# A change to a kernel

A Trainium2 kernel in raw Bass. Each change is traced through the code before it is run; then its result is given, and at the end why.

## The inputs

The reference program's inputs, by name, type and shape:

~~~text
x: float32 [4, 256, 256]
ctx_1024: float32 [4, 256, 128]
g_xattn: float32 [1]
g_ffn: float32 [1]
L0_xattn_in_proj_w: float32 [256, 128]
L0_xattn_conv_w: float32 [256, 4]
L0_xattn_conv_b: float32 [256]
L0_xattn_x_proj_w: float32 [40, 256]
L0_xattn_dt_proj_w: float32 [256, 8]
L0_xattn_dt_proj_b: float32 [256]
L0_xattn_A_log: float32 [256, 16]
L0_xattn_D: float32 [256]
L0_ffn_w_gate: float32 [1024, 256]
L0_ffn_w_up: float32 [1024, 256]
L0_ffn_w_down: float32 [256, 1024]
~~~

## The kernel

This version passes the check below. Parts that the changes do not touch are left out, as marked.

~~~python
import math
from contextlib import ExitStack
import concourse.bass as bass
from concourse import mybir
F32 = mybir.dt.float32
BF16 = mybir.dt.bfloat16
ALU = mybir.AluOpType
ACT = mybir.ActivationFunctionType
AX = mybir.AxisListType
P = 128
B, L, E = 4, 256, 256
DM, DS, DR, DC = 128, 16, 8, 4
I = 1024
HALF = E // P
LC = L // P
NI = I // P
# ... lines 17 to 26 left out
FOLDS = NI.bit_length() - 1
DT0 = 96
class Chain:
    def __init__(self, sem, per_batch):
        self.sem, self.per_batch = sem, per_batch
# ... lines 32 to 34 left out
    def __call__(self, ins):
        self.count += 1
        ins.then_inc(self.sem, 1)
        self.eng.wait_ge(self.sem, self.base + self.count)
    def end(self):
        assert self.count == self.per_batch, (self.count, self.per_batch)
def gated_ssm_ffn(nc, x, ctx_1024, g_xattn, g_ffn, in_proj_w, conv_w, conv_b, x_proj_w, dt_proj_w, dt_proj_b,
                  A_log, D, w_gate, w_up, w_down, ident, hadamard, out):
    stack = ExitStack()
    with stack:
        def sb(name, shape, dt=F32):
            return stack.enter_context(nc.sbuf_tensor(name, shape, dt))
        def sem(name):
            return stack.enter_context(nc.semaphore(name))
# ... lines 49 to 126 left out
        hT = sb("hT", [P, LC, NI, P])
# ... lines 128 to 135 left out
        am2 = sb("am2", [P, LC])
        sc2 = sb("sc2", [P, LC])
        dq2 = sb("dq2", [P, LC])
        tq = ctxs[:].rearrange("p b c d -> p (b c d)")
        q2 = wq[:, 2].rearrange("p (t n) -> p t n", t=LC)
        q2T = sb("q2T", [P, LC, NI, P], BF16)
        ot = sb("ot", [P, LC, E])
        BC, GP, UP = (stack.enter_context(nc.psum_tensor(n, [P, 2 * 512], F32)) for n in ("BC", "GP", "UP"))
        PB, PC = BC[:, 0:512], BC[:, 512:1024]
        PY = stack.enter_context(nc.psum_tensor("PY", [P, 512], F32))
        yg = PY[:].rearrange("p (c e) -> p c e", c=LC)
        X = stack.enter_context(nc.psum_tensor("X", [P, 512], F32))[:]
        bank4, bank5 = GP[:, 0:512], GP[:, 512:1024]
        bank6, bank7 = UP[:, 0:512], UP[:, 512:1024]
        mean1, ve1, nt1 = (UP[:, 8 * i:8 * (i + 1)] for i in range(3))
        wgT = wT[:, 0].rearrange("p (h i) -> p h i", h=HALF)
        wuT = wT[:, 1].rearrange("p (h i) -> p h i", h=HALF)
        wdT = wT[:, 2].rearrange("p (a o) -> p a o", a=NI)
        ld_consts, ld_ctx0, ld_inw, ld_taps, ld_small, ld_ctx, ld_x, ld_had, ld_gate = (
            sem(n) for n in ("ld_consts", "ld_ctx0", "ld_inw", "ld_taps", "ld_small", "ld_ctx", "ld_x", "ld_had",
                             "ld_gate"))
        ld_cb, ld_conv, ld_w = sem("ld_cb"), sem("ld_conv"), [sem(f"ld_w{i}") for i in range(3)]
        zeroed, consts, decay_zeroed = sem("zeroed"), sem("consts"), sem("decay_zeroed")
        pe_setup, act_setup, dve_setup = sem("pe_setup"), sem("act_setup"), sem("dve_setup")
        act_gate, dve_aneg, dve_consts = sem("act_gate"), sem("dve_aneg"), sem("dve_consts")
        dve_stat1, act_r1, dve_r1 = sem("dve_stat1"), sem("act_r1"), sem("dve_r1")
        wabs_done, pe_wsum, dve_winv, pool_wt, dve_wq, pe_wT, dve_wT = (
            sem(n) for n in ("wabs_done", "pe_wsum", "dve_winv", "pool_wt", "dve_wq", "pe_wT", "dve_wT"))
        act_tap, dve_conv, dve_drive = sem("act_tap"), sem("dve_conv"), sem("dve_drive")
        dve_fold = sem("dve_fold")
        pe_B, act_B, act_decay, pool_drive, dve_scan, pe_C, dve_prod, pe_acc = (
            sem(n) for n in ("pe_B", "act_B", "act_decay", "pool_drive", "dve_scan", "pe_C", "dve_prod", "pe_acc"))
        pe_xin, dve_inwk, act_conv, act_u, pe_xdbl, pool_split, act_dtlo, pe_draw = (
            sem(n) for n in ("pe_xin", "dve_inwk", "act_conv", "act_u", "pe_xdbl", "pool_split", "act_dtlo", "pe_draw"))
        act_spread, act_sp, delta_ready, du_ready, act_sz, pe_szT, act_szT, pe_y, dve_x2 = (
            sem(n) for n in ("act_spread", "act_sp", "delta_ready", "du_ready", "act_sz", "pe_szT", "act_szT",
                             "pe_y", "dve_x2"))
        dve_yg = sem("dve_yg")
        pe_drive, pe_BT, act_BT, pe_duT, act_duT = (
# ... lines 175 to 183 stand in the diff
        stored = [sem(f"stored_{t}") for t in range(LC)]
        pool_front_link = Chain(sem("pool_front_link"), 4)
        dve_front_link = Chain(sem("dve_front_link"), 3)
        dve_once = sem("dve_once")
        act_r2_link = Chain(sem("act_r2_link"), 1)
        act_sp_link = Chain(sem("act_sp_link"), 1)
        pool_stage = sem("pool_stage")
        pool_split_link = Chain(sem("pool_split_link"), 2)
        pool_gs, dve_dq = sem("pool_gs"), sem("dve_dq")
        dve_ln_link = Chain(sem("dve_ln_link"), 2)
        pool_ln_link = Chain(sem("pool_ln_link"), 3)
        dve_sc_link = Chain(sem("dve_sc_link"), 2)
        dve_amax = sem("dve_amax")
        act_raw = sem("act_raw")
        low_set = sem("low_set")
        block = stack.enter_context(nc.Block())
        def front_bank(n):
            return bank4 if n < 2 else X
        def BT_part(n):
            return (X if n == 0 else front_bank(n))[:, L:L + LC * DS]
        def duT_bank(n):
            return bank4 if n == 1 else X
        def dt_bank(n):
            return bank5 if n < 2 else X
        def gateT_bank(k):
            return bank6 if k == 0 else X
        def tokens_bank(f):
            return bank6 if f == 0 else X
        def drive_bank(h):
            return (PB, bank7)[h]
        def ffn_bank(f, t):
            return (GP, UP)[t] if f == B - 1 else GP
        def transform_bank(f, t):
            if f < B - 2:
                return GP
            return BC if (f, t) in ((B - 2, 1), (B - 1, 0)) else UP
        def q2_bank(f, t):
            if f < B - 2:
                return bank6
            return X if (f, t) == (B - 1, 1) else PY[:]
        def drives_before(m):
            return m - DVE_DRIVES
        def du_of(n, eng, ops):
            if n >= 2:
                eng.wait_ge(pe_duT, n - 1)
            eng.wait_ge(delta_ready, n + 1)
            ops.tensor_tensor(du[:, n % 2], delta[:, n % 2], u[:, n % 3], ALU.mult).then_inc(du_ready, 1)
        def softplus_tail(n, eng, ops, link, part):
            if part == 0:
                link.begin(eng, n - 1)
                eng.wait_ge(act_sp, n + 1)
                link(ops.tensor_scalar(spm[:], spe[:], 1.0, 1.0, ALU.mult, ALU.add))
                link(ops.tensor_scalar(spm[:], spm[:], 1.0, -1.0, ALU.mult, ALU.add))
                link(ops.tensor_tensor(spm[:], spm[:], spe[:], ALU.subtract))
            if part == 1:
                if n >= 2:
                    eng.wait_ge(act_decay, STEPS * (n - 1))
                link(ops.tensor_tensor(spl[:], spl[:], spm[:], ALU.subtract))
                ops.tensor_tensor(delta[:, n % 2], spl[:], spr[:], ALU.add).then_inc(delta_ready, 1)
            if part == 2:
                du_of(n, eng, ops)
                link.end()
        @block.sync
        def _(sp):
            cr = tiles(ctx_1024)
            sp.dma_start(ctxs[:, 0], cr[:, 0:LC]).then_inc(ld_ctx0, 16)
            sp.dma_start(inw[:], in_proj_w.rearrange("(h p) d -> p h d", p=P)).then_inc(ld_inw, 16)
            with nc.allow_non_contiguous_dma(reason="one value per partition"):
                sp.dma_start(cb[:], conv_b.rearrange("(h p) -> p h", p=P)).then_inc(ld_cb, 16)
            sp.dma_start(xpw[:], x_proj_w).then_inc(ld_small, 16)
            sp.wait_ge(zeroed, 1)
            sp.dma_start(dtw[:, :, DT0:DT0 + DR], dt_proj_w.rearrange("(h p) r -> p h r", p=P)).then_inc(ld_small, 16)
            with nc.allow_non_contiguous_dma(reason="one value per partition"):
                for dst, src in ((dtb, dt_proj_b), (dskip, D)):
                    sp.dma_start(dst[:], src.rearrange("(h p) -> p h", p=P)).then_inc(ld_conv, 16)
            sp.dma_start(ctxs[:, 1:B].rearrange("p b c d -> p (b c) d"), cr[:, LC:B * LC]).then_inc(ld_ctx, 16)
            sp.dma_start(wnat[:, 0].rearrange("p (a h) -> p a h", a=NI),
                         w_gate.rearrange("(a p) h -> p a h", p=P)).then_inc(ld_w[0], 16)
            sp.dma_start(xs[:].rearrange("p b c d -> p (b c) d"), tiles(x)).then_inc(ld_x, 16)
            sp.dma_start(wnat[:, 1].rearrange("p (a h) -> p a h", a=NI),
                         w_up.rearrange("(a p) h -> p a h", p=P)).then_inc(ld_w[1], 16)
# ... lines 265 to 274 stand in the diff
        def _(pe):
            def setup():
                pe.wait_ge(ld_consts, 16)
                pe.wait_ge(ld_ctx0, 16)
                for c in range(LC):
                    last = nc.tensor.transpose(bank4[:, P * c:P * (c + 1)], ctxs[:, 0, c], id32[:])
                last.then_inc(pe_setup, 1)
                pe.wait_ge(ld_inw, 16)
                for h in range(HALF):
                    last = nc.tensor.transpose(bank5[:, P * h:P * (h + 1)], inw[:, h], id32[:])
                last.then_inc(pe_setup, 1)
            def setup_x_dbl():
                pe.wait_ge(ld_small, 16 * 2)
                for h in range(HALF):
                    last = nc.tensor.transpose(PY[:, P * h:P * h + DR + 2 * DS], xpw[:, P * h:P * (h + 1)],
                                               id32[0:DR + 2 * DS, 0:DR + 2 * DS])
                last.then_inc(pe_setup, 1)
            def setup_dt():
                pe.wait_ge(ld_small, 16 * 2)
                for h in range(HALF):
                    last = nc.tensor.transpose(PB[0:DT0 + DR, P * h:P * (h + 1)], dtw[:, h], id32[:])
                last.then_inc(pe_setup, 1)
            def setup_in_proj():
                pe.wait_ge(dve_inwk, 2)
                for k in range(DC):
                    for h in range(HALF):
                        last = nc.tensor.transpose(UP[:, E * k + P * h:E * k + P * (h + 1)], inwk[:, k, h], id32[:])
                last.then_inc(pe_setup, 1)
            def first_in_proj():
                pe.wait_ge(dve_setup, 2)
                for h in range(HALF):
                    last = nc.tensor.matmul(bank4[:, L * h:L * (h + 1)], inw0T[:, P * h:P * (h + 1)], ctxT[:, 0, :],
                                            start=True, stop=True)
                last.then_inc(pe_xin, 1)
            def setup_late():
                pe.wait_ge(ld_ctx, 16)
                pe.wait_ge(act_setup, 1)
                for b in range(1, B):
                    for c in range(LC):
                        at = (b - 1) * L + P * c
# ... lines 315 to 328 left out
            def drive_rows(m, h):
# ... lines 330 to 332 left out
                elif h == 0:
# ... lines 334 to 351 left out
            def du_T(n):
# ... lines 353 to 355 left out
                elif n == 1:
# ... lines 357 to 359 left out
                elif n == 2:
                    pe.wait_ge(act_conv, 2)
                else:
                    pe.wait_ge(act_qT, 2)
# ... lines 364 to 404 left out
            def in_proj(n, h):
                if h > 0:
                    pass
                elif n == 1:
# ... lines 409 to 412 left out
                elif n == 2:
# ... lines 414 to 436 left out
            def dt_proj(n):
# ... lines 438 to 440 left out
                elif n == 1:
# ... lines 442 to 450 left out
            def gate_T(k):
# ... lines 452 to 454 left out
                elif k + 1 < B:
                    pe.wait_ge(act_spread, k + 2)
                else:
                    pe.wait_ge(act_duT, B)
                    pe.wait_ge(act_qT, k - 1)
# ... lines 460 to 464 left out
            def tokens_T(f):
                pe.wait_ge(rounded, f + 1)
                if f == 0:
                    pe.wait_ge(dve_wT, 6)
                elif f + 1 < B:
                    pe.wait_ge(act_szT, f + 2)
                else:
                    pe.wait_ge(act_szT, B)
                    pe.wait_ge(act_qT, B - 1)
# ... lines 474 to 477 left out
                last.then_inc(pe_qT, 1)
            def gate(f, t):
                if f < B - 1:
                    pe.wait_ge(act_qT, f + 1)
                else:
                    pe.wait_ge(dve_qT, 1)
# ... lines 484 to 486 left out
                elif f < B - 1 and t == 0:
                    pe.wait_ge(act_tq, LC * f)
                elif f < B - 1:
                    pe.wait_ge(act_sg, LC * f + 1)
                elif t == 0:
# ... lines 492 to 494 left out
                tokens_by(f, t, wgT, pe_gate)
            def up(f, t):
                if f == B - 1:
                    pe.wait_ge(act_sg, LC * f + t + 1)
                elif t == 0:
                    pe.wait_ge(act_sg, LC * f + 2)
                else:
                    pe.wait_ge(dve_mul, LC * f + 1)
                tokens_by(f, t, wuT, pe_up)
            def tokens_by(f, t, w, done):
                for i in range(2):
                    for h in range(HALF):
                        last = nc.tensor.matmul(ffn_bank(f, t)[:, 512 * i:512 * (i + 1)], qT[:, h, P * t:P * (t + 1)],
                                                w[:, h, 512 * i:512 * (i + 1)],
                                                start=(h == 0), stop=(h == HALF - 1))
                last.then_inc(done, 1)
            def inter_T(f, t):
                if f < B - 1:
                    pe.wait_ge(pool_fold, LC * f + t + 1)
                else:
                    pe.wait_ge(dve_fold, FOLDS * (t + 1))
                if t == 1:
                    pe.wait_ge(act_tp, LC * f + 1)
                    if f < B - 2:
                        pe.wait_ge(act_tq, LC * f + 1)
                elif f < B - 1:
                    pe.wait_ge(dve_mul, LC * f + 2)
                for a in range(NI):
                    last = nc.tensor.transpose(GP[:, P * a:P * (a + 1)], fold[:, t, P * a:P * (a + 1)], id32[:])
                last.then_inc(pe_tp, 1)
            def hadamard_mm(f, t):
                pe.wait_ge(act_tp, LC * f + t + 1)
                if f == t == 0:
                    pe.wait_ge(ld_had, 16)
                if f == B - 2:
                    pe.wait_ge(dve_scan, HALF * B * STEPS)
                    if t == 0:
                        pe.wait_ge(dve_out, LC * (B - 2))
                    else:
                        pe.wait_ge(dve_prod, B * STEPS)
                elif (f, t) == (B - 1, 0):
                    pe.wait_ge(act_tq, LC * f)
                elif f == B - 1:
                    pe.wait_ge(dve_mul, LC * f + 2)
                dst = transform_bank(f, t)
                for a in range(NI):
                    last = nc.tensor.matmul(dst[:, P * a:P * (a + 1)], hT[:, t, a, :], had[:], start=True, stop=True)
# ... lines 542 to 553 stand in the diff
                else:
                    pe.wait_ge(dve_qT, 1)
                for a in range(NI):
                    last = nc.tensor.transpose(q2_bank(f, t).bitcast(BF16)[:, P * a:P * (a + 1)],
                                               q2[:, t, P * a:P * (a + 1)], id16[:])
# ... lines 559 to 565 stand in the diff
                    last = nc.tensor.matmul(q2_bank(f, t)[:, 0:E], q2T[:, t, a, :], wdT[:, a, :],
                                            start=(a == 0), stop=(a == NI - 1))
                last.then_inc(pe_dn, 1)
            def weight_sum():
                pe.wait_ge(wabs_done, 3)
                pe.wait_ge(act_szT, 1)
                nc.tensor.matmul(bank6[:, 0:3], onesf[:], wsum[:], start=True, stop=True).then_inc(pe_wsum, 1)
            def weight_T(i):
                m, part = divmod(i, 2)
                pe.wait_ge(dve_wq, m + 1)
                if i == 0:
                    pe.wait_ge(dve_winv, 1)
                if i >= 2:
                    pe.wait_ge(dve_wT, i - 1)
                if i == 1:
                    pe.wait_ge(act_spread, 2)
                bk = (bank6 if i % 2 == 0 else bank5).bitcast(BF16)
                for k in range(8):
                    if m < 2:
                        blk = wq[:, m].rearrange("p (a h c) -> p h a c", a=NI, h=HALF)[:, part, k, :]
                    else:
                        a, oh = 4 * part + k // 2, k % 2
                        blk = wq[:, m].rearrange("p (o a c) -> p o a c", o=HALF, a=NI)[:, oh, a, :]
                    last = nc.tensor.transpose(bk[:, P * k:P * (k + 1)], blk, id16[:])
                last.then_inc(pe_wT, 1)
            setup()
            first_in_proj()
            setup_x_dbl()
            setup_dt()
            setup_in_proj()
            setup_late()
            x_dbl(0)
            dt_proj(0)
            first_B_T()
            B_rows(0)
            in_proj(1, 0)
            du_T(0)
            B_rows(1)
            C_rows(0)
# ... lines 605 to 675 left out
            drive_rows(14, 0)
            drive_rows(14, 1)
            C_rows(13)
            gate(0, 1)
            drive_rows(15, 0)
            drive_rows(15, 1)
            up(0, 0)
            C_rows(14)
            up(0, 1)
            drive_rows(16, 0)
            drive_rows(16, 1)
            accumulate(12)
            C_rows(15)
            drive_rows(17, 0)
            accumulate(13)
            drive_rows(17, 1)
            accumulate(14)
            dt_proj(3)
            drive_rows(18, 0)
            C_rows(16)
            accumulate(15)
            C_rows(17)
            drive_rows(18, 1)
            accumulate(16)
            inter_T(0, 0)
            drive_rows(19, 0)
            C_rows(18)
            drive_rows(19, 1)
            drive_rows(20, 0)
            hadamard_mm(0, 0)
            drive_rows(20, 1)
            accumulate(17)
            inter_T(0, 1)
            drive_rows(21, 0)
            C_rows(19)
            gate_T(2)
            C_rows(20)
            drive_rows(21, 1)
            hadamard_mm(0, 1)
# ... lines 715 to 721 stand in the diff
            du_T(3)
            gate(1, 0)
            drive_rows(23, 0)
            drive_rows(23, 1)
            gate(1, 1)
            accumulate(20)
            drive_rows(24, 0)
            up(1, 0)
            drive_rows(24, 1)
            C_rows(22)
# ... lines 732 to 738 stand in the diff
            drive_rows(25, 1)
            accumulate(23)
            gate_T(3)
            C_rows(24)
            down(0, 1)
            drive_rows(26, 0)
            C_rows(25)
            drive_rows(26, 1)
            drive_rows(27, 0)
            inter_T(1, 0)
            hadamard_mm(1, 0)
            drive_rows(27, 1)
            C_rows(26)
            accumulate(24)
            inter_T(1, 1)
# ... lines 754 to 760 stand in the diff
            tokens_T(2)
            drive_rows(29, 0)
            gate(2, 0)
            drive_rows(29, 1)
            C_rows(28)
            gate(2, 1)
            drive_rows(30, 0)
            up(2, 0)
            drive_rows(30, 1)
            down(1, 0)
            drive_rows(31, 0)
            up(2, 1)
# ... lines 773 to 779 stand in the diff
            down(1, 1)
            C_rows(31)
            accumulate(30)
            accumulate(31)
            inter_T(2, 0)
            hadamard_mm(2, 0)
            inter_T(2, 1)
            hadamard_mm(2, 1)
            q2_T(2, 0)
            tokens_T(3)
            gate(3, 0)
            down(2, 0)
            up(3, 0)
            gate(3, 1)
            up(3, 1)
            inter_T(3, 0)
            q2_T(2, 1)
            hadamard_mm(3, 0)
            inter_T(3, 1)
            down(2, 1)
            hadamard_mm(3, 1)
            q2_T(3, 0)
            down(3, 0)
            q2_T(3, 1)
            down(3, 1)
        @block.scalar
        def _(act):
            def setup_loads():
                act.dma_start(id32[:], ident).then_inc(ld_consts, 16)
                act.dma_start(cw[:], conv_w.rearrange("(h p) k -> p h k", p=P)).then_inc(ld_taps, 16)
                act.dma_start(gates[:, 0:1], g_xattn.partition_broadcast(P)).then_inc(ld_gate, 16)
                act.dma_start(gates[:, 1:2], g_ffn.partition_broadcast(P)).then_inc(ld_gate, 16)
                act.dma_start(alog[:], A_log.rearrange("(h p) n -> p h n", p=P)).then_inc(ld_gate, 16)
            def first_tap():
                act.wait_ge(consts, 1)
                act.wait_ge(ld_taps, 16)
                act.wait_ge(ld_cb, 16)
                act.wait_ge(pe_xin, 1)
                for h in range(HALF):
# ... lines 819 to 821 left out
            def xpw_out():
                act.wait_ge(pe_setup, 3)
                xp = PY[:, 0:HALF * P].rearrange("p (h k) -> p h k", h=HALF)
                nc.scalar.copy(xpwT[:, :, 0:DT0].rearrange("p h (i k) -> p h i k", i=3),
                               xp[:, :, DR:DR + 2 * DS].unsqueeze(2).to_broadcast([P, HALF, 3, 2 * DS]))
                nc.scalar.copy(xpwT[:, :, DT0:DT0 + DR], xp[:, :, 0:DR]).then_inc(act_setup, 1)
            def dtw_out():
                act.wait_ge(pe_setup, 4)
                nc.scalar.copy(dtwT[DT0:DT0 + DR, :], PB[DT0:DT0 + DR, 0:E]).then_inc(act_setup, 1)
# ... lines 831 to 838 left out
            def inw_out():
                act.wait_ge(pe_setup, 5)
                nc.scalar.copy(inwT[:].rearrange("p k e -> p (k e)"), UP[:]).then_inc(act_setup, 1)
            def ctx_out():
                act.wait_ge(pe_setup, 6)
                nc.scalar.copy(ctxT[:, 1:3], PC.rearrange("p (b l) -> p b l", b=2))
                nc.scalar.copy(ctxT[:, 3], PY[:, 0:L]).then_inc(act_setup, 1)
# ... lines 846 to 854 left out
            def copy_B(m):
                act.wait_ge(pe_B, m + 1)
                nc.scalar.copy(Bs[:, m], PB.rearrange("p (n l) -> p n l", n=NB)).then_inc(act_B, 1)
# ... lines 858 to 870 left out
            def copy_BT(n):
# ... lines 872 to 877 left out
                nc.scalar.copy(BT[:, n % 2], BT_part(n).rearrange("p (c k) -> p c k", c=LC)).then_inc(act_BT, 1)
            def copy_duT(n):
# ... lines 880 to 882 left out
                nc.scalar.copy(duT[:, n % 2], duT_bank(n).rearrange("p (c e) -> p c e", c=LC)).then_inc(act_duT, 1)
# ... lines 884 to 889 left out
            def silu_u(n):
# ... lines 891 to 893 left out
                elif n == 1:
# ... lines 895 to 912 left out
            def high_pieces(n):
# ... lines 914 to 916 left out
                nc.scalar.copy(high[:], front_bank(n)[0:2 * 2 * DS, 0:L]).then_inc(act_high, 1)
                nc.scalar.copy(raw[:], front_bank(n)[0:2 * 2 * DS, 0:L]).then_inc(act_raw, 1)
                nc.scalar.copy(bc3[4 * DS:6 * DS, n], front_bank(n)[4 * DS:6 * DS, 0:L]).then_inc(act_high0, 1)
            def dt_rows(n):
                act.wait_ge(pe_xdbl, n + 1)
                nc.scalar.copy(dtlo[DT0:DT0 + DR, :], front_bank(n)[DT0:DT0 + DR, 0:L]).then_inc(act_dtlo, 1)
# ... lines 923 to 936 left out
                nc.scalar.activation(spl[:], spe[:], ACT.Ln, bias=one_c[:]).then_inc(act_sp, 1)
                link.end()
            def gate_out(k):
                act.wait_ge(pe_szT, k + 1)
                if k >= 1:
                    act.wait_ge(dve_x2, k)
                nc.scalar.activation(szT[:], gateT_bank(k).rearrange("p (c e) -> p c e", c=LC), ACT.Copy,
                                     scale=tg[:, 0:1]).then_inc(act_szT, 1)
            def rstd2(f):
                link = act_r2_link.begin(act, f)
                act.wait_ge(dve_stat2, f + 1)
                link(nc.scalar.activation(ln2[:], mv2[:, :, 1], ACT.Ln, bias=eps_c[:]))
                nc.scalar.activation(r2[:], ln2[:], ACT.Exp, bias=zero_c[:], scale=-0.5).then_inc(act_r2, 1)
                link.end()
            def second_norm(f):
                act.wait_ge(pool_r2, f + 1)
                for c in range(LC):
                    last = nc.scalar.activation(xn[:, c], x2[:, f % 2, c], ACT.Identity, bias=mr2[:, c:c + 1],
                                                scale=rn2[:, c:c + 1])
                last.then_inc(act_xn, 1)
            def scale_tokens(f):
                act.wait_ge(dve_ainv, f + 1)
                for c in range(LC):
                    last = nc.scalar.activation(xn[:, c], xn[:, c], ACT.Identity, bias=magic_c[:], scale=ainv[:, c:c + 1])
                last.then_inc(act_xr, 1)
            def silu_gate(f, t):
                act.wait_ge(pe_gate, LC * f + t + 1)
                act.wait_ge(pool_gs, f + 1)
                nc.scalar.activation(sg[:, t], ffn_bank(f, t)[:], ACT.Silu, bias=zero_c[:], scale=gs[:, t:t + 1]).then_inc(act_sg, 1)
            def inter_out(f, t):
                act.wait_ge(pe_tp, LC * f + t + 1)
                nc.scalar.copy(hT[:, t].rearrange("p a c -> p (a c)"), GP[:]).then_inc(act_tp, 1)
            def quant_down(f, t):
                act.wait_ge(dve_sc, LC * f + t + 1)
                if LC * f + t >= 1:
                    act.wait_ge(rounded_down, LC * f + t)
                nc.scalar.activation(tq, transform_bank(f, t)[:], ACT.Identity, bias=magic_c[:], scale=sc2[:, t:t + 1]
                                     ).then_inc(act_tq, 1)
            def tokens_out_early(f):
# ... lines 976 to 985 stand in the diff
                nc.scalar.preload_act_table_set("natural_log_exp_and_others")
            setup_loads()
            for_silu()
            first_tap()
            xpw_out()
            dtw_out()
            inw_out()
            tanh_gates()
            silu_u(0)
            ctx_out()
            for_exp()
            dt_rows(0)
            weight_abs(0)
            exp_A()
            high_pieces(0)
            softplus(0)
            copy_B(0)
            copy_BT(0)
            first_rstd()
            weight_abs(1)
            decays(0)
            decays(1)
            copy_B(1)
            for_silu()
            copy_duT(0)
            silu_z(0)
            silu_u(1)
            for_exp()
            decays(2)
            dt_rows(1)
            decays(3)
            copy_BT(1)
            high_pieces(1)
            decays(4)
            softplus(1)
            decays(5)
            weight_abs(2)
            gate_out(0)
            decays(6)
# ... lines 1025 to 1039 left out
            decays(12)
            rstd2(0)
            gate_out(1)
            decays(13)
            decays(14)
            second_norm(0)
            decays(15)
            for_silu()
            conv_out(3)
            silu_u(3)
            scale_tokens(0)
            copy_duT(2)
            dt_rows(3)
            tokens_out_early(0)
            copy_BT(3)
            high_pieces(3)
            silu_gate(0, 0)
            silu_z(2)
            silu_gate(0, 1)
            for_exp()
            decays(16)
            decays(17)
            decays(18)
            decays(19)
            decays(20)
            decays(21)
            softplus(3)
            decays(22)
            inter_out(0, 0)
            decays(23)
            rstd2(1)
            quant_down(0, 0)
            second_norm(1)
            inter_out(0, 1)
            scale_tokens(1)
            gate_out(2)
            for_silu()
            silu_z(3)
            tokens_out_early(1)
# ... lines 1079 to 1092 stand in the diff
            decays(30)
            gate_out(3)
            rstd2(2)
            quant_down(1, 0)
            inter_out(1, 1)
            second_norm(2)
            for_silu()
            scale_tokens(2)
            quant_down(1, 1)
# ... lines 1102 to 1111 stand in the diff
            inter_out(2, 1)
            second_norm(3)
            quant_down(2, 0)
            scale_tokens(3)
            silu_gate(3, 0)
            silu_gate(3, 1)
            quant_down(2, 1)
            inter_out(3, 0)
            inter_out(3, 1)
            quant_down(3, 0)
            quant_down(3, 1)
        @block.gpsimd
        def _(pool):
            def drives(m):
                b, j = divmod(m, STEPS)
                pool.wait_ge(act_BT, b + 1)
                pool.wait_ge(act_duT, b + 1)
                if m >= RING + DVE_DRIVES:
                    pool.wait_ge(pe_drive, HALF * drives_before(m - RING + 1))
                for c in range(LC):
                    for n in range(NB):
                        last = nc.gpsimd.tensor_scalar(driveT[:, m % RING, c, n], duT[:, b % 2, c],
                                                       BT[:, b % 2, c, NB * j + n:NB * j + n + 1], 1.0, ALU.mult, ALU.mult)
                last.then_inc(pool_drive, 1)
            def token_factors(f):
                pool.wait_ge(dve_amax, f + 1)
                pool.wait_ge(dve_winv, 1)
                if f >= 1:
                    pool.wait_ge(act_sg, LC * f)
                    pool.wait_ge(dve_mul, LC * f)
                for c in range(LC):
                    nc.gpsimd.tensor_scalar(gs[:, c:c + 1], amax[:, c:c + 1], wmean[:, 0:1], 1.0, ALU.mult, ALU.mult)
                for c in range(LC):
                    last = nc.gpsimd.tensor_scalar(us[:, c:c + 1], amax[:, c:c + 1], wmean[:, 1:2], 1.0, ALU.mult, ALU.mult)
                last.then_inc(pool_gs, 1)
            def round_tokens_early(f):
                pool.wait_ge(act_xr, f + 1)
# ... lines 1149 to 1154 stand in the diff
                pool.wait_ge(act_high, n + 1)
                pool.wait_ge(act_raw, n + 1)
                link(nc.gpsimd.tensor_tensor(rest[:], raw[:], high[:], ALU.subtract))
                link(nc.gpsimd.tensor_scalar(mid[:], rest[:], low_rows[:], 1.0, ALU.mult, ALU.mult))
                nc.gpsimd.tensor_tensor(bc3[0:4 * DS, n], rest[:], mid[:], ALU.subtract).then_inc(pool_split, 1)
                link.end()
            def second_rstd(f):
                link = pool_ln_link.begin(pool, f)
                pool.wait_ge(dve_stat2, f + 1)
                pool.wait_ge(act_r2, f + 1)
                cols = [slice(c, c + 1) for c in range(LC)]
                for c in range(LC):
                    ins = nc.gpsimd.tensor_scalar(ve2[:, cols[c]], mv2[:, c, 1:2], LN_EPS, r2[:, cols[c]], ALU.add, ALU.mult)
                link(ins)
                for c in cols:
                    ins = nc.gpsimd.tensor_scalar(nt2[:, c], ve2[:, c], r2[:, c], -0.5, ALU.mult, ALU.mult)
                link(ins)
                for c in cols:
                    ins = nc.gpsimd.tensor_scalar(rn2[:, c], nt2[:, c], 1.5, r2[:, c], ALU.add, ALU.mult)
                link(ins)
                for c in range(LC):
                    ins = nc.gpsimd.tensor_scalar(mr2[:, cols[c]], mv2[:, c, 0:1], rn2[:, cols[c]], -1.0, ALU.mult, ALU.mult)
                ins.then_inc(pool_r2, 1)
                link.end()
            def fold_tile(f, t, stage):
                if stage == 0:
                    pool.wait_ge(dve_mul, LC * f + t + 1)
                else:
                    pool.wait_ge(pool_stage, (FOLDS - 1) * (LC * f + t) + stage)
                src, dst = ((inter, fold), (fold, inter))[stage % 2]
                done = pool_stage if stage + 1 < FOLDS else pool_fold
                gap = NI >> (stage + 1)
                src, dst = (v[:, t].rearrange("p (g s w) -> p g s w", s=2, w=gap * P) for v in (src, dst))
                nc.gpsimd.tensor_tensor(dst[:, :, 0, :], src[:, :, 0, :], src[:, :, 1, :], ALU.add)
                nc.gpsimd.tensor_tensor(dst[:, :, 1, :], src[:, :, 0, :], src[:, :, 1, :], ALU.subtract).then_inc(done, 1)
            def weight_scale(m):
                pool.wait_ge(dve_winv, 1)
                pool.wait_ge(ld_w[m], 16)
                nc.gpsimd.tensor_scalar(wnat[:, m], wnat[:, m], winv[:, m:m + 1], MAGIC, ALU.mult, ALU.add
# ... lines 1194 to 1295 left out
        def _(dve):
# ... lines 1297 to 1389 left out
            def stats2(f, link):
# ... lines 1391 to 1397 left out
                ins.then_inc(dve_stat2, 1)
# ... lines 1399 to 1402 left out
                link(nc.vector.tensor_reduce(amax[:], xn[:], AX.X, ALU.max, apply_absolute_value=True))
                cols = [slice(c, c + 1) for c in range(LC)]
                for c in cols:
                    ins = nc.vector.tensor_scalar(amax[:, c], amax[:, c], Q_EPS, 1.0 / QB, ALU.max, ALU.mult)
                ins.then_inc(dve_amax, 1)
                dve.wait_ge(dve_amax, f + 1)
                nc.vector.reciprocal(ainv[:], amax[:]).then_inc(dve_ainv, 1)
                link.end()
            def round_tokens(f):
                dve.wait_ge(act_xr, f + 1)
                nc.vector.tensor_scalar(q[:], xn[:], MAGIC + QB - 1, MAGIC, ALU.min, ALU.subtract).then_inc(rounded, 1)
            def tokens_out(f):
                dve.wait_ge(pe_qT, f + 1)
                nc.vector.tensor_scalar(qT[:], X.bitcast(BF16)[:, 0:HALF * L].rearrange("p (h l) -> p h l", h=HALF),
                                        -QB, None, ALU.max).then_inc(dve_qT, 1)
            def gate_times_up(f, t):
                dve.wait_ge(act_sg, LC * f + t + 1)
                dve.wait_ge(pe_up, LC * f + t + 1)
                dve.wait_ge(pool_gs, f + 1)
                nc.vector.scalar_tensor_tensor(out=inter[:, t], in0=ffn_bank(f, t)[:], scalar=us[:, t:t + 1], in1=sg[:, t],
                                               op0=ALU.mult, op1=ALU.mult).then_inc(dve_mul, 1)
            def fold_last(t):
                dve.wait_ge(dve_mul, LC * (B - 1) + t + 1)
                for i in range(FOLDS):
                    src, dst = ((inter, fold), (fold, inter))[i % 2]
                    gap = NI >> (i + 1)
                    src, dst = (v[:, t].rearrange("p (g s w) -> p g s w", s=2, w=gap * P) for v in (src, dst))
                    nc.vector.tensor_tensor(dst[:, :, 0, :], src[:, :, 0, :], src[:, :, 1, :], ALU.add)
                    nc.vector.tensor_tensor(dst[:, :, 1, :], src[:, :, 0, :], src[:, :, 1, :], ALU.subtract).then_inc(dve_fold, 1)
                    if i + 1 < FOLDS:
                        dve.wait_ge(dve_fold, FOLDS * t + i + 1)
            def absmax2(f, t):
                link = dve_sc_link.begin(dve, LC * f + t)
                dve.wait_ge(pe_h, LC * f + t + 1)
                a = am2[:, t:t + 1]
                link(nc.vector.tensor_reduce(a, transform_bank(f, t)[:], AX.X, ALU.max, apply_absolute_value=True))
                link(nc.vector.tensor_scalar(a, a, Q_EPS, 1.0 / QB, ALU.max, ALU.mult))
                nc.vector.reciprocal(sc2[:, t:t + 1], a).then_inc(dve_sc, 1)
                nc.vector.tensor_scalar(dq2[:, t:t + 1], a, wdn[:], None, ALU.mult).then_inc(dve_dq, 1)
# ... lines 1442 to 1450 stand in the diff
                dve.wait_ge(pe_dn, LC * f + t + 1)
                dve.wait_ge(dve_dq, LC * f + t + 1)
                if f >= 1:
                    dve.wait_ge(stored[t], 16 * f)
                nc.vector.scalar_tensor_tensor(out=ot[:, t], in0=q2_bank(f, t)[:, 0:E], scalar=dq2[:, t:t + 1],
                                               in1=x2[:, f % 2, t], op0=ALU.mult, op1=ALU.add).then_inc(dve_out, 1)
            def weight_means():
                dve.wait_ge(pe_wsum, 1)
                dve.wait_ge(act_gate, 1)
                link_once(nc.vector.tensor_scalar(wmean[:], bank6[:, 0:3], 1.0 / (2 * P * I), Q_EPS, ALU.mult, ALU.max))
                nc.vector.tensor_tensor(wdn[:], wmean[:, 2:3], tg[:, 1:2], ALU.mult)
                nc.vector.reciprocal(winv[:], wmean[:]).then_inc(dve_winv, 1)
            def weight_round(m):
                dve.wait_ge(pool_wt, m + 1)
                nc.vector.tensor_scalar(wq[:, m], wnat[:, m], MAGIC + 1.0, MAGIC, ALU.min, ALU.subtract).then_inc(dve_wq, 1)
            def weight_out(i):
                dve.wait_ge(pe_wT, i + 1)
                nc.vector.tensor_scalar(wT[:].rearrange("p m n -> p (m n)")[:, I * i:I * (i + 1)],
                                        (bank6 if i % 2 == 0 else bank5).bitcast(BF16), -1.0, None, ALU.max
                                        ).then_inc(dve_wT, 1)
            def first_norm():
                dve.wait_ge(ld_x, 16)
                for i in range(B * LC):
                    last = nc.vector.bn_stats(st1[:, i], xs[:, i // LC, i % LC])
                link_once(last)
                for i in range(B * LC):
                    last = nc.vector.bn_aggr(mv1[:, i], st1[:, i])
                last.then_inc(dve_stat1, 1)
                dve.wait_ge(dve_stat1, 1)
                dve.wait_ge(act_setup, 3)
                nc.vector.tensor_copy(mean1, mv1[:, :, 0])
                link_once(nc.vector.tensor_scalar(ve1, mv1[:, :, 1], LN_EPS, None, ALU.add))
            pick_rows()
            first_tokens_out()
            first_inw_out()
            inw_taps()
            first_conv()
            first_norm()
            negate_A()
# ... lines 1490 to 1647 left out
def tiles(t):
    return t.rearrange("b l n -> (b l) n").rearrange("(c p) n -> p c n", p=P)
# ... lines 1650 to 1670 left out
~~~

## The check

Each version is built for the chip and then run in the instruction-level simulator with its race detector on. The run must end, and the outputs must be finite and agree with the reference within bounds. A version can fail by a data race, a semaphore race, a deadlock, NaN or inf, wrong values, a read of memory that it has not written, or a refusal by the build. The simulator fills memory that was never written with NaN and refuses most reads of bytes that still belong to an earlier tile. The race detector takes semaphore waits and drains, with what follows from them, as order. Queue order serves between TensorE's matmuls and transposes, except in the row-tile case below; on another engine it does not order a compute instruction's write after an earlier compute instruction's read, whatever the distance. It also counts as data races, when nothing orders them, two engines on one PSUM bank and 32-partition quadrant, reads included; two matmuls from different row tiles of one tiling mode into one bank and quadrant; and two Pool instructions in which different Q7 cores both read or both write the same 16 partitions, the cores being counted from each operand's start partition. A wait on an engine's compute instruction covers its earlier compute instructions. Most reads of SBUF or PSUM bytes last written under another tensor's name are refused, padding included.

## Change 1, to the kernel above

~~~diff
--- before.py
+++ after.py
@@ -175,9 +175,9 @@
             sem(n) for n in ("pe_drive", "pe_BT", "act_BT", "pe_duT", "act_duT"))
         act_high, act_high0, pool_diag = sem("act_high"), sem("act_high0"), sem("pool_diag")
         pool_r2, act_xn, dve_ainv, act_xr = (sem(n) for n in ("pool_r2", "act_xn", "dve_ainv", "act_xr"))
-        dve_stat2, act_r2, rounded, pe_qT, dve_qT, pe_gate, pe_up, act_sg, dve_mul, act_qT, act_q2T = (
+        dve_stat2, act_r2, rounded, pe_qT, dve_qT, pe_gate, pe_up, act_sg, dve_mul, act_qT, turned = (
             sem(n) for n in ("dve_stat2", "act_r2", "rounded", "pe_qT", "dve_qT", "pe_gate", "pe_up", "act_sg", "dve_mul",
-                          "act_qT", "act_q2T"))
+                          "act_qT", "turned"))
         pool_fold, pe_tp, act_tp, pe_h, dve_sc, act_tq, rounded_down, pe_q2T, dve_q2T, pe_dn, dve_out = (
             sem(n) for n in ("pool_fold", "pe_tp", "act_tp", "pe_h", "dve_sc", "act_tq", "rounded_down", "pe_q2T", "dve_q2T",
                              "pe_dn", "dve_out"))
@@ -265,10 +265,22 @@
             sp.dma_start(wnat[:, 2].rearrange("p (o i) -> p o i", o=HALF),
                          w_down.rearrange("(o p) i -> p o i", p=P)).then_inc(ld_w[2], 16)
             sp.dma_start(had[:], hadamard).then_inc(ld_had, 16)
-            for b in range(B):
-                for t in range(LC):
-                    sp.wait_ge(dve_out, LC * b + t + 1)
-                    sp.dma_start(tiles(out)[:, LC * b + t], ot[:, t]).then_inc(stored[t], 16)
+            def turn_down(f, t):
+                sp.wait_ge(rounded_down, LC * f + t + 1)
+                if f >= 1:
+                    sp.wait_ge(pe_dn, LC * (f - 1) + t + 1)
+                sp.dma_start(q2T[:, t], q2[:, t], transpose=True).then_inc(turned, 16)
+            def store(b, t):
+                sp.wait_ge(dve_out, LC * b + t + 1)
+                sp.dma_start(tiles(out)[:, LC * b + t], ot[:, t]).then_inc(stored[t], 16)
+            for f in range(B - 2):
+                turn_down(f, 0)
+                turn_down(f, 1)
+                store(f, 0)
+                store(f, 1)
+            for f in range(B - 2, B):
+                store(f, 0)
+                store(f, 1)
             for t in range(LC):
                 sp.wait_ge(stored[t], 16 * B)
         @block.tensor
@@ -542,12 +554,7 @@
                 last.then_inc(pe_h, 1)
             def q2_T(f, t):
                 pe.wait_ge(rounded_down, LC * f + t + 1)
-                if f < B - 2:
-                    if f + t > 0:
-                        pe.wait_ge(dve_out, LC * f + t)
-                    else:
-                        pe.wait_ge(act_qT, 1)
-                elif (f, t) == (B - 2, 0):
+                if (f, t) == (B - 2, 0):
                     pe.wait_ge(dve_x2, B)
                 elif (f, t) != (B - 1, 1):
                     pe.wait_ge(dve_out, LC * f + t)
@@ -559,7 +566,11 @@
                 last.then_inc(pe_q2T, 1)
             def down(f, t):
                 if f < B - 2:
-                    pe.wait_ge(act_q2T, LC * f + t + 1)
+                    pe.wait_ge(turned, 16 * (LC * f + t + 1))
+                    if f + t > 0:
+                        pe.wait_ge(dve_out, LC * f + t)
+                    else:
+                        pe.wait_ge(act_qT, 1)
                 else:
                     pe.wait_ge(dve_q2T, LC * (f - B + 2) + t + 1)
                 for a in range(NI):
@@ -715,7 +726,6 @@
             accumulate(18)
             drive_rows(22, 0)
             drive_rows(22, 1)
-            q2_T(0, 0)
             C_rows(21)
             tokens_T(1)
             accumulate(19)
@@ -732,7 +742,6 @@
             accumulate(21)
             down(0, 0)
             accumulate(22)
-            q2_T(0, 1)
             C_rows(23)
             drive_rows(25, 0)
             up(1, 1)
@@ -754,7 +763,6 @@
             drive_rows(28, 0)
             accumulate(25)
             hadamard_mm(1, 1)
-            q2_T(1, 0)
             accumulate(26)
             C_rows(27)
             drive_rows(28, 1)
@@ -773,7 +781,6 @@
             drive_rows(31, 1)
             C_rows(29)
             accumulate(27)
-            q2_T(1, 1)
             accumulate(28)
             C_rows(30)
             accumulate(29)
@@ -976,10 +983,6 @@
                 act.wait_ge(pe_qT, f + 1)
                 nc.scalar.copy(qT[:], tokens_bank(f).bitcast(BF16)[:, 0:HALF * L].rearrange("p (h l) -> p h l", h=HALF)
                                ).then_inc(act_qT, 1)
-            def q2_out_early(f, t):
-                act.wait_ge(pe_q2T, LC * f + t + 1)
-                nc.scalar.copy(q2T[:, t], q2_bank(f, t).bitcast(BF16).rearrange("p (a c) -> p a c", a=NI)
-                               ).then_inc(act_q2T, 1)
             def for_silu():
                 nc.scalar.preload_act_table_set("silu_and_others")
             def for_exp():
@@ -1079,14 +1082,12 @@
             quant_down(0, 1)
             copy_duT(3)
             silu_gate(1, 0)
-            q2_out_early(0, 0)
             silu_gate(1, 1)
             for_exp()
             decays(24)
             decays(25)
             decays(26)
             decays(27)
-            q2_out_early(0, 1)
             decays(28)
             decays(29)
             inter_out(1, 0)
@@ -1102,10 +1103,8 @@
             tokens_out_early(2)
             silu_gate(2, 0)
             silu_gate(2, 1)
-            q2_out_early(1, 0)
             for_exp()
             decays(31)
-            q2_out_early(1, 1)
             inter_out(2, 0)
             rstd2(3)
             for_silu()
@@ -1149,6 +1148,8 @@
                 nc.gpsimd.tensor_scalar(q[:], xn[:], MAGIC + QB - 1, MAGIC, ALU.min, ALU.subtract).then_inc(rounded, 1)
             def round_down_early(f, t):
                 pool.wait_ge(act_tq, LC * f + t + 1)
+                if f >= 1:
+                    pool.wait_ge(turned, 16 * (LC * (f - 1) + t + 1))
                 nc.gpsimd.tensor_scalar(q2[:, t], tq, MAGIC + QB - 1, MAGIC, ALU.min, ALU.subtract).then_inc(rounded_down, 1)
             def split(n):
                 link = pool_split_link.begin(pool, n)
@@ -1442,9 +1443,13 @@
                 link.end()
             def round_down(f, t):
                 dve.wait_ge(act_tq, LC * f + t + 1)
+                if f == B - 2:
+                    dve.wait_ge(turned, 16 * (LC * (f - 1) + t + 1))
                 nc.vector.tensor_scalar(q2[:, t], tq, MAGIC + QB - 1, MAGIC, ALU.min, ALU.subtract).then_inc(rounded_down, 1)
             def q2_out(f, t):
-                dve.wait_ge(pe_q2T, LC * f + t + 1)
+                dve.wait_ge(pe_q2T, LC * (f - B + 2) + t + 1)
+                if f == B - 2:
+                    dve.wait_ge(pe_dn, LC * (f - 1) + t + 1)
                 nc.vector.tensor_scalar(q2T[:, t], q2_bank(f, t).bitcast(BF16).rearrange("p (a c) -> p a c", a=NI),
                                         -QB, None, ALU.max).then_inc(dve_q2T, 1)
             def result(f, t):
~~~

### Trace

1. The hunks, in order.
- Semaphores: `act_q2T` is replaced by `turned`.
- SP: new `turn_down(f, t)`, a transposing DMA `q2[:, t]` to `q2T[:, t]` for f = 0, 1, adding 16 to `turned`; stores are interleaved with it.
- PE `q2_T`: the `f < B - 2` branch goes.
- PE `down`, f < 2: waits on `turned`, and takes over the `dve_out` / `act_qT` waits for `bank6`.
- PE program: `q2_T(0,0)`, `(0,1)`, `(1,0)`, `(1,1)` are removed.
- ACT: `q2_out_early` and its four calls are removed.
- Pool `round_down_early`: waits on `turned` for f >= 1.
- DVE `round_down`: waits on `turned` for f = 2.
- DVE `q2_out`: `pe_q2T` count rebased; waits on `pe_dn` for f = 2.

2. Is the DMA legal? `q2 = wq[:, 2].rearrange("p (t n) -> p t n", t=LC)` gives `q2[:, t]` the shape [128, 1024]; PE transposes it with `id16` into a BF16 view, so it is a 2-byte tensor. `q2T[:, t]` is [128, 8, 128] BF16 in SBUF. The Trainium skill, "DMA: Bandwidth & Descriptors", asks of a transpose: an SP or ACT queue, an SBUF destination, a 2-byte dtype, a partition count that is a multiple of 16, 32-byte alignment. SP, SBUF, bf16 and 128 fit. The offsets are t × 2048 bytes. All transposes come from SP, so there is one transposing stream. Whether the builder maps a 2-D source onto this 3-D destination as eight 128×128 blocks, `q2T[p, a, c] = q2[c, 128a + p]`, the Trainium skill does not say; no finding rests on it.

3. The values that `turned` takes. Four DMAs add 16 each: (0,0), (0,1), (1,0), (1,1), totals 16, 32, 48, 64 if they finish one after another. The waits:
- PE `down`: 16, 32, 48, 64 for (0,0), (0,1), (1,0), (1,1).
- Pool `round_down_early(1, t)`: 16, 32.
- DVE `round_down(2, t)`: 48, 64.

SP never waits on `turned`. Each DMA is issued after `rounded_down` and, for f = 1, `pe_dn`. The question: is each wait at 16·k ordered before the issue of DMA k+1?

4. First trip: `turn_down(0, 1)` against the wait at 16. It is issued after `sp.wait_ge(rounded_down, 2)` alone. That increment comes from `round_down_early(0, 1)`, behind `act_tq` >= 2, from `quant_down(0, 1)`. Its waits are `dve_sc` >= 2 and `rounded_down` >= 1. `dve_sc` >= 2 comes from `absmax2(0, 1)`, behind `pe_h` >= 2, from `hadamard_mm(0, 1)`. In the PE program `hadamard_mm(0, 1)` stands before `tokens_T(1)`, `gate(1, 0)`, `up(1, 0)` and only then `down(0, 0)`, which holds `pe.wait_ge(turned, 16)`. On ACT `quant_down(0, 1)` stands before `copy_duT(3)` and `silu_gate(1, 0)`; the calls ahead of it need PE work such as `tokens_T(1)`, `inter_T(0, 1)`, `gate_T(2)`, all ahead of `down(0, 0)`. Pool's wait at 16 sits in `round_down_early(1, 0)`, whose `rounded_down` increment is the third, so it follows the second. The full Pool and DVE orders are left out; the printed chain carries no wait on `turned`. So the second DMA can be issued while the first is still in flight, and no wait at 16 precedes it.

5. Does the shared queue close it? The same skill page warns that a DMA is split over up to 16 engines which each add 1, that completion is not first-in first-out per issuing engine, and that with two DMAs in flight on one semaphore the early completions of the later one can fill the count before the earlier one has landed. So `pe.wait_ge(turned, 16)` in `down(0, 0)` can be met by, say, 12 increments of (0,0) and 4 of (0,1). In the old code `act_q2T` came from one compute engine; the passing code keeps DMAs apart by `stored[t]`, and waits on shared load semaphores only at the full total, as in `ld_small, 16 * 2`. The wait at 16 is one that different increments can meet, and the read of `q2T[:, 0]` behind it is left uncovered.

6. Later trips. `turn_down(1, 0)` waits `pe_dn` >= 1, after `down(0, 0)`, and SP first passes `store(0, 1)` with `dve_out` >= 2, whose `result(0, 1)` waits `pe_dn` >= 2, after `down(0, 1)` and its wait at 32. Thus 32 is the full total of two DMAs, with the third ordered behind it. `turn_down(1, 1)` waits `rounded_down` >= 4 and `pe_dn` >= 2. `hadamard_mm(1, 1)` and `quant_down(1, 1)` stand before `down(1, 0)` and do not depend on it, so the waits at 48 (PE `down(1, 0)`, DVE `round_down(2, 0)`) repeat the fault of step 5. The value 64 is the final total and is unambiguous.

7. Can SP's new order deadlock? The order is turn (0,0), turn (0,1), store (0,0), store (0,1), turn (1,0), and so on. `down(0, 0)` needs only turn (0,0). `result(0, 0)` has no `stored` wait. Turn (0,1) needs only PE work that stands before `down(0, 0)`, such as `tokens_T(1)` in step 4. Turn (1,0) needs `down(0, 1)`, which stands before `inter_T(1, 0)`. `result(1, t)` waits `stored[t]` >= 16, issued earlier on SP. Whether a DVE `result` stands ahead of an `absmax2` in a harmful order lies in lines left out. The printed lines form no cycle.

8. Counts on `pe_q2T`. Four increments remain, in PE order (2,0), (2,1), (3,0), (3,1); `q2_out` waits `LC * (f - 2) + t + 1` = 1, 2, 3, 4. They agree.

9. Waits lost with the removed blocks. The `bank6` waits moved into `down`: `act_qT` >= 1 covers the read of `tokens_bank(0)`, `dve_out` >= 1, 2, 3 cover the previous `result`. `q2_out(2, t)` overwrites `q2T[:, t]` after `pe_dn` >= 3 + t, which covers `down(1, t)`. `turn_down(1, t)` overwrites it after `pe_dn` >= 1 + t. `q2[:, t]` is rewritten behind `turned`, sound at 32 and 64, exposed to step 5 at 16 and 48. The removed ACT copies read `bank6`; the later writers of `UP`, `hadamard_mm(2, 0)` with `dve_out` >= 4, keep their wait.

10. Values. The removed ACT copy had no `-QB` clamp, and neither has the DMA, so f = 0, 1 see the same numbers if the block layout of step 2 holds.

11. Weighing. A refusal or a different layout from the transposing DMA is possible but rests on builder behaviour that is not known. The fault supported by the printed lines is the wait on `turned` at 16: two unordered DMAs feed it, and the lack of order is in the program on every schedule. It is met at f = 0, before the same fault at 48 and before any stale read of `q2T[:, 0]` that follows from it. The forecast is a semaphore race on `turned`.

Verdict before the run: it fails with a semaphore race (chance of passing: 17 in 100).

### Result

The version failed with a semaphore race.

~~~text
SemaphoreRace: SP (I-69) increments semaphore 185:turned from 16 to 32 and is not ordered after PE (I-1026)'s wait for it >= 16, which can be met by SP (I-67) (incremented it to 16) and also by this update: on hardware the wait may pass after either.
~~~

## Trying a fix

Steps 4 and 5 found this: SP (I-67) and SP (I-69) are `turn_down(0, 0)` and `turn_down(0, 1)`, and PE (I-1026) is the wait at 16 in `down(0, 0)`. Step 6's waits at 48 share it. One semaphore per buffer half `t` cures both.

~~~diff
--- before.py
+++ after.py
@@ -176,7 +176,8 @@
         act_high, act_high0, pool_diag = sem("act_high"), sem("act_high0"), sem("pool_diag")
         pool_r2, act_xn, dve_ainv, act_xr = (sem(n) for n in ("pool_r2", "act_xn", "dve_ainv", "act_xr"))
-        dve_stat2, act_r2, rounded, pe_qT, dve_qT, pe_gate, pe_up, act_sg, dve_mul, act_qT, turned = (
+        dve_stat2, act_r2, rounded, pe_qT, dve_qT, pe_gate, pe_up, act_sg, dve_mul, act_qT = (
             sem(n) for n in ("dve_stat2", "act_r2", "rounded", "pe_qT", "dve_qT", "pe_gate", "pe_up", "act_sg", "dve_mul",
-                          "act_qT", "turned"))
+                          "act_qT"))
+        turned = [sem(f"turned_{t}") for t in range(LC)]
         pool_fold, pe_tp, act_tp, pe_h, dve_sc, act_tq, rounded_down, pe_q2T, dve_q2T, pe_dn, dve_out = (
             sem(n) for n in ("pool_fold", "pe_tp", "act_tp", "pe_h", "dve_sc", "act_tq", "rounded_down", "pe_q2T", "dve_q2T",
@@ -270,5 +271,5 @@
                 if f >= 1:
                     sp.wait_ge(pe_dn, LC * (f - 1) + t + 1)
-                sp.dma_start(q2T[:, t], q2[:, t], transpose=True).then_inc(turned, 16)
+                sp.dma_start(q2T[:, t], q2[:, t], transpose=True).then_inc(turned[t], 16)
             def store(b, t):
                 sp.wait_ge(dve_out, LC * b + t + 1)
@@ -567,5 +568,5 @@
             def down(f, t):
                 if f < B - 2:
-                    pe.wait_ge(turned, 16 * (LC * f + t + 1))
+                    pe.wait_ge(turned[t], 16 * (f + 1))
                     if f + t > 0:
                         pe.wait_ge(dve_out, LC * f + t)
@@ -1150,5 +1151,5 @@
                 pool.wait_ge(act_tq, LC * f + t + 1)
                 if f >= 1:
-                    pool.wait_ge(turned, 16 * (LC * (f - 1) + t + 1))
+                    pool.wait_ge(turned[t], 16 * f)
                 nc.gpsimd.tensor_scalar(q2[:, t], tq, MAGIC + QB - 1, MAGIC, ALU.min, ALU.subtract).then_inc(rounded_down, 1)
             def split(n):
@@ -1445,5 +1446,5 @@
                 dve.wait_ge(act_tq, LC * f + t + 1)
                 if f == B - 2:
-                    dve.wait_ge(turned, 16 * (LC * (f - 1) + t + 1))
+                    dve.wait_ge(turned[t], 16 * f)
                 nc.vector.tensor_scalar(q2[:, t], tq, MAGIC + QB - 1, MAGIC, ALU.min, ALU.subtract).then_inc(rounded_down, 1)
             def q2_out(f, t):
~~~

Each `turned[t]` receives 16 twice. `turn_down(1, t)` follows `pe_dn` at 1 + t and `rounded_down` at 3 + t, hence both the PE and the Pool wait at 16. PE and DVE wait at 32, the final total. One semaphore is added and no new wait edge. The remaining risk is the block layout that the transposing DMA gives `q2T`, which would show as wrong values; passing is more likely. Chance of passing: 74 in 100.

The patched version passed the check.

The run confirms that with one semaphore per `t` the race is gone and the simulated values agree; it was not run on a chip. The patch cures the fault and still lets both transposes of a batch be in flight together. The cause's "Step 6's waits at 48 share it" holds for PE `down(1, 0)` alone: DVE's wait in `round_down(2, 0)` comes after `down(1, 1)` and its wait at 64. No run tested the hunks singly.

## Why change 1 failed

A wait for a count of DMA increments shows by itself that the increments it counts have come only if each increment that it did not count is ordered after the wait or after the increments that it counted. `turn_down(0, 1)` is ordered after neither the wait at 16 nor the completion of `turn_down(0, 0)`. The Trainium skill, "DMA: Bandwidth & Descriptors", gives the mechanism on a chip: `down(0, 0)` could read `q2T[:, 0]` before it has landed. Before the change `act_q2T` was raised only by ACT copies, which complete in queue order.

The trace in hindsight. Steps 4 and 5 decided it. Steps 6 and 9 overstate the exposure. DVE's wait at 48 in `round_down(2, 0)` follows `act_tq` >= 5, which leads back through `quant_down(2, 0)` and `absmax2(2, 0)` to `hadamard_mm(2, 0)`; that call stands after `down(1, 1)` and its wait at 64, so all four DMAs have landed. Pool's wait at 16 in `round_down_early(1, 0)` follows `act_tq` >= 3, which leads back in the same way to `hadamard_mm(1, 0)`, after `down(0, 1)` and its wait at 32. The rewrites of `q2[:, 0]` that step 9 calls exposed are therefore covered, and of the two waits at 48 only the one in PE `down(1, 0)` leaves an access uncovered. Steps 4 and 7 rested partly on Pool and DVE orders that are left out, and said so. The passing run settles the doubt of step 2 for the simulator: the build accepts the transposing DMA and the values agree. The patched version keeps SP's order, so step 7 holds. The fault at 48 was not reported by a run; the patched version has no such wait.

To carry over. When a change replaces a compute engine's counting semaphore by DMA completions, check for each wait below the final total that every later DMA on that semaphore is issued only after that wait, or after the DMAs that it counts have completed. Where neither holds, give each slot its own semaphore, or wait for the full total of the DMAs that can be in flight together.
